# A change to a kernel

A Trainium2 kernel in raw Bass. Each change is traced through the code before it is run; then its result is given, and at the end why.

## The inputs

From the reference program:

~~~python
kernel_name = 'mk_flamingo_gated_d1_seqx_r8_f01f62'
~~~

The reference program's inputs, by name, type and shape:

~~~text
x: float32 [4, 256, 256]
fside_BxS2xS2_0: float32 [4, 256, 256]
ctx_1024: float32 [4, 256, 128]
g_xattn: float32 [1]
g_ffn: float32 [1]
L0_ffn_expert_wealth: float32 [8]
L0_ffn_conf_W: float32 [8, 256]
L0_ffn_conf_b: float32 [8]
L0_ffn_base_gate: float32 [256, 896]
L0_ffn_base_up: float32 [256, 896]
L0_ffn_base_down: float32 [896, 256]
L0_ffn_gate_A: float32 [8, 256, 64]
L0_ffn_gate_B: float32 [8, 64, 896]
L0_ffn_up_A: float32 [8, 256, 64]
L0_ffn_up_B: float32 [8, 64, 896]
L0_ffn_down_A: float32 [8, 896, 64]
L0_ffn_down_B: float32 [8, 64, 256]
~~~

## The kernel

This version passes the check below. Parts that the changes do not touch are left out, as marked.

~~~python
from contextlib import ExitStack
import concourse.bass as bass
from concourse import mybir
ALU = mybir.AluOpType
ACT = mybir.ActivationFunctionType
F32 = mybir.dt.float32
F32R = mybir.dt.float32r
I32 = mybir.dt.int32
U32 = mybir.dt.uint32
BF16 = mybir.dt.bfloat16
AX_X = mybir.AxisListType.X
P = 128
# ... lines 13 to 17 left out
GE = 2
# ... lines 19 to 32 left out
def build(nc, x, fside, ctxw, g_xattn, g_ffn, wealth, conf_W, conf_b,
          base_gate, base_up, base_down, gate_A, gate_B, up_A, up_B, down_A, down_B, xn, gun, yg, out):
    NB, S, H = x.shape
    I2 = ctxw.shape[2]
    E, _, R = gate_A.shape
    I = base_gate.shape[1]
    ER = E * R
    SCALING = 16.0 / 64.0
    TB = S // P
    NT = NB * TB
    HC, EC, IC = H // P, ER // P, I // P
    IH = I // 2
    K = 2
    NG = K * NT
    PAIRS = NG * P
    G = E // GE
    GR = GE * R
    PT = pair_tiles(PAIRS, G)
    assert yg.shape[0] == PAIRS + PT * P and GR == P and NG * P == 2 * NB * S
    assert PT % 2 == 1
    LATE = 2
    assert TB == 2 and HC == 2 and I2 == P and ER == 512 and IH <= 512 and fside.shape[1] == S
    stack = ExitStack()
    with stack:
# ... lines 57 to 62 left out
        xs_all = sb("x_resid", [P, NT, H])
# ... lines 64 to 67 left out
        WdA_hi = sb("WdA_hi", [P, IC, E, R], F32R)
        WdA_lo = sb("WdA_lo", [P, IC, E, R], F32R)
# ... lines 70 to 73 left out
        dest = sb("dest", [P, PT], I32)
        tok = sb("tok", [P, PT], I32)
        mask = sb("mask", [P, G, GE])
        share = sb("share", [P, K, NT])
        warm = sb("warm", [P, 1])
        gates = sb("gates", [P, 2])
        latew = sb("latew", [P, LATE])
# ... lines 81 to 86 left out
        with part1:
            def s1(name, shape, dt=F32):
                return sb(name, shape, dt, part1)
            bst = s1("bst", [P, NT, 6])
            mv = s1("mv", [P, NT, 2])
            rstd = s1("rstd", [P, NT])
# ... lines 93 to 108 left out
            bst2 = s1("bst2", [P, NT, 6])
            mv2 = s1("mv2", [P, NT, 2])
            rstd2 = s1("rstd2", [P, NT])
# ... lines 112 to 117 left out
            bids = s1("bids", [P, NT, E])
            eq = s1("eq", [P, NT, E])
            pick = s1("pick", [P, K, NT, E])
# ... lines 121 to 135 left out
            slot = s1("slot", [P, NG, G])
# ... lines 137 to 149 left out
            best = s1("best", [P, 2, NT])
            key = s1("key", [P, NT])
            tiebreak = s1("tiebreak", [P, E])
            dif = s1("dif", [P, NT])
# ... lines 154 to 168 left out
            with quant:
# ... lines 170 to 173 left out
                lates = sb("lates", [P, NG, LATE], F32, quant)
                lateb = sb("lateb", [P, NG, 3, LATE], BF16, quant)
        part2 = ExitStack()
        with part2:
            def s2(name, shape, dt=F32):
                return sb(name, shape, dt, part2)
            xin = s2("xin", [P, H])
# ... lines 181 to 188 stand in the diff
            hbuf = s2("hbuf", [P, I])
            hT_hi = s2("hT_hi", [P, IC, P], F32R)
            hT_lo = s2("hT_lo", [P, IC, P], F32R)
            zb = s2("zb", [P, GE, R])
            zT_hi = s2("zT_hi", [P, P], F32R)
            zT_lo = s2("zT_lo", [P, P], F32R)
            yb = s2("yb", [P, H])
            nil = raw[:, 0, 0:H]
            icount = raw[:, 2:4, :].rearrange("p a w -> p (a w)")[:, 0:NT * P].bitcast(I32)
            latet = s2("latet", [P, LATE])
            onehot = s2("onehot", [P, LATE, NT * P], F32R)
# ... lines 200 to 206 left out
        with part3:
            yr = sb("yr", [P, K, NT, H], F32, part3)
            y_hi = sb("y_hi", [P, LATE, H], F32R, part3)
            y_lo = sb("y_lo", [P, LATE, H], F32R, part3)
# ... lines 211 to 214 left out
        with psum:
# ... lines 216 to 219 left out
            pX = ps("pX", [P, 512], F32, psum)
# ... lines 221 to 241 left out
        s_conf, s_resid, s_wlo2 = sem("s_conf"), sem("s_resid"), sem("s_wlo2")
# ... lines 243 to 253 left out
        s_xT, s_xhi, s_xlo = sem("s_xT"), sem("s_xhi"), sem("s_xlo")
        s_A, s_xac, s_xaT, s_xahi, s_xalo = sem("s_A"), sem("s_xac"), sem("s_xaT"), sem("s_xahi"), sem("s_xalo")
        s_g, s_u, s_silu, s_h = sem("s_g"), sem("s_u"), sem("s_silu"), sem("s_h")
# ... lines 257 to 263 left out
        s_prep, d_nil, s_onehot = sem("s_prep"), sem("d_nil"), sem("s_onehot")
# ... lines 265 to 275 left out
        for gu, w in enumerate((base_gate, base_up)):
            for c in range(HC):
                add_rows(w[c * P:(c + 1) * P, :], Wbase_hi[:, gu, c, :], Wbase_lo[:, gu, c, :])
        for c in range(HC):
            for gu, w in enumerate((gate_A, up_A)):
                add([(view(len(chunks)).rearrange("p (e r) -> p e r", e=E), w[:, c * P:(c + 1) * P, :].rearrange("e h r -> h e r"))],
                    WA_hi[:, c, gu].rearrange("p g r -> p (g r)"), WA_lo[:, c, gu].rearrange("p g r -> p (g r)"), ER)
        CH_A = len(chunks)
        for gu, w in enumerate((gate_B, up_B)):
            for g in range(G):
                add_rows(w[GE * g:GE * (g + 1)].rearrange("e r i -> (e r) i"), WB[:, gu, GE * g, :], WB[:, gu, GE * g + 1, :])
        CH_B = len(chunks)
        for c in range(IC):
# ... lines 289 to 294 left out
        CH_1 = len(chunks)
        for c0 in range(0, IC, 2):
            c1 = min(c0 + 2, IC)
# ... lines 298 to 301 left out
        NCH = len(chunks)
        landed = []
        for n in range(NCH):
            landed.append((landed[n - RING] if n >= RING else 0) + 16 * len(chunks[n][0]))
        PRE = NT - 2
        def results(b, k):
            g0 = (k * NT + TB * b) * P
            return yg[g0:g0 + TB * P, :].rearrange("(t p) h -> p t h", p=P)
# ... lines 310 to 315 left out
        def is_mixed(j):
            return isinstance(j, int) and j < G
# ... lines 318 to 332 left out
        def h_bank(i):
            return pT[:, i, 0:512 if i == 0 else (IC - 4) * P]
        block = stack.enter_context(nc.Block())
        @block.sync
        def _(sp):
# ... lines 338 to 342 left out
            for n, (moves, _, _, _) in enumerate(chunks):
                if n >= RING:
                    sp.wait_ge(s_wlo, min(n - RING + 1, CH_1))
                for dst, src in moves:
                    sp.dma_start(dst, src).then_inc(d_raw[n % RING], 16)
            sp.wait_ge(s_u, PT)
            sp.wait_ge(s_g, PT)
            sp.wait_ge(d_nil, 16 * LATE)
            sp.wait_ge(d_y, 16 * (PT - LATE))
# ... lines 352 to 360 left out
        def _(pool):
# ... lines 362 to 368 left out
            g.affine_select(out=ident[:, :], in_=ident[:, :], compare_op=ALU.not_equal, fill=1.0, base=0,
                            pattern=[[-1, P]], channel_multiplier=1).then_inc(s_ident, 1)
# ... lines 371 to 374 left out
            g.affine_select(out=before[:, :], in_=before[:, :], compare_op=ALU.is_ge, fill=0.0, base=-1,
                            pattern=[[1, P]], channel_multiplier=-1).then_inc(s_before, 1)
# ... lines 377 to 381 left out
            g.iota(icol[:, :], pattern=[[1, P]], base=0, channel_multiplier=0).then_inc(s_iota, 1)
            g.iota(irow[:, :], pattern=[[1, 1]], base=0, channel_multiplier=1).then_inc(s_iota, 1)
            g.iota(ipad[:, :], pattern=[[P, PT]], base=PAIRS, channel_multiplier=1).then_inc(s_iota, 1)
            def split_lo(n):
# ... lines 386 to 390 left out
                g.tensor_tensor(lo, src, hi, ALU.subtract).then_inc(s_wlo, 1)
# ... lines 392 to 444 left out
            def gather(j):
                if j:
                    pool.wait_ge(s_xT, j)
                g.indirect_dma_start(out=xin[:, :], out_offset=None, in_=xn,
                                     in_offset=bass.IndirectOffsetOnAxis(ap=tok[:, j:j + 1], axis=0)).then_inc(d_xin, 16)
            def gather_base(j):
# ... lines 451 to 453 left out
                g.indirect_dma_start(out=bin_[:, (j + 1) % 2].rearrange("p a i -> p (a i)"), out_offset=None, in_=gun,
                                     in_offset=bass.IndirectOffsetOnAxis(ap=tok[:, j:j + 1], axis=0)).then_inc(d_bin[j % 2], 16)
            def scatter(j):
                pool.wait_ge(s_yc, j + 1)
                g.indirect_dma_start(out=yg, out_offset=bass.IndirectOffsetOnAxis(ap=dest[:, j:j + 1], axis=0),
                                     in_=yb[:, :], in_offset=None).then_inc(d_y, 16)
            pool.wait_ge(s_plan, 1)
            pool.wait_ge(d_xn, 16 * NB)
            pool.wait_ge(s_share, 3)
# ... lines 463 to 468 stand in the diff
                if g >= 2:
                    pool.wait_ge(s_turned, 2 * (g - 1))
                nc.gpsimd.tensor_copy(held_B[:, g % 2], pair_B(g, 0)).then_inc(s_held, 1)
            pool.wait_ge(s_direct, 1)
            gather_base(1)
            pool.wait_ge(s_direct, 2)
# ... lines 475 to 504 stand in the diff
                    late_onehot(j - 8)
            for b in range(NB):
                pool.wait_ge(s_out1, TB * (b + 1))
                pool.wait_ge(s_second, b + 1)
# ... lines 509 to 511 left out
        def _(act):
# ... lines 513 to 519 left out
            def split(count, end=CH_1):
                for _ in range(count):
# ... lines 522 to 529 left out
                    a.copy(hi, src).then_inc(s_whi, 1)
# ... lines 531 to 557 left out
            def w_row(b):
# ... lines 559 to 561 left out
                a.copy(rowb[:, 0, :], A[4 + b][:, 0:S]).then_inc(s_wrow, 1)
            def c_row(b):
# ... lines 564 to 566 left out
                a.copy(rowb[:, 1, :], A[4 + b][:, 0:S]).then_inc(s_crow, 1)
# ... lines 568 to 581 left out
            def resid(b):
                act.wait_ge(s_x2, TB * (b + 1))
                a.copy(xs_all[:, TB * b:TB * (b + 1), :].rearrange("p t h -> p (t h)"), A[b][:, :]).then_inc(s_resid, 1)
            def x2_hi(b):
                act.wait_ge(s_x2Tp, b + 1)
                a.dma_start(xn[b * S:(b + 1) * S, :].rearrange("(t p) h -> p t h", p=P), q1[:, b, 0:2, :]).then_inc(d_xn, 16)
                a.copy(x2T_hi[:, b].rearrange("p c s -> p (c s)"), A[4 + b][:, :]).then_inc(s_x2hi, 1)
            def unit_out(u):
                t, gu, i = unit_of(u)
# ... lines 591 to 596 left out
                a.copy(brow[:, k % 3, i * IH:(i + 1) * IH], unit_bank(u)[:, 0:IH]).then_inc(s_copied, 1)
                if i == 1:
                    act.wait_ge(s_copied, u + 1)
                    a.dma_start(gun[t * P:(t + 1) * P, gu * I:(gu + 1) * I], brow[:, k % 3, :]).then_inc(d_bn[k % 3], 16)
# ... lines 601 to 681 left out
            act.wait_ge(s_plan, 1)
            act.wait_ge(d_xn, 16 * NB)
            act.wait_ge(s_share, 3)
            def x_hi(j):
                act.wait_ge(s_xT, j + 1)
# ... lines 687 to 692 stand in the diff
                if not (isinstance(j, int) and j == 0):
                    act.wait_ge(s_xaT, j)
                if is_mixed(j):
                    for e in range(GE):
                        ins = a.activation(xa[:, :, e, :], pX[:, H:2 * H].rearrange("p (a e r) -> p a e r", a=2, e=GE)[:, :, e, :],
                                           ACT.Copy, scale=mask[:, j, e:e + 1])
                else:
# ... lines 700 to 711 stand in the diff
                return act.value_load(eid[0:1, at(j)], min_val=0, max_val=E - 1)
            def down_A_expert(j, i, e):
                if isinstance(j, int) and j == 0:
                    act.wait_ge(s_wlo, CH_DA)
                else:
                    act.wait_ge(s_down, j)
                to, w = ((Wd_hi, WdA_hi), (Wd_lo, WdA_lo))[i]
                a.copy(to[:, :, H:down_cols(j)], w[:, :, at(e, GE if is_mixed(j) else 1), :].rearrange("p c a r -> p c (a r)")).then_inc(s_Wd, 1)
            def silu(j):
                act.wait_ge(s_gadd, j)
                a.activation(gb[:, :], gb[:, :], ACT.Silu).then_inc(s_silu, 1)
            def h_hi(j, i, first=False):
                act.wait_ge(s_hT, 2 * j + i + 1)
                if i == 0 and not first:
                    act.wait_ge(s_down, j)
                a.copy(hT_hi[:, h_chunks(i), :].rearrange("p c q -> p (c q)"), h_bank(i)).then_inc(s_hhi, 1)
            def z_out(j, first=False, bank=pY[:, H:H + GR]):
                act.wait_ge(s_down, j + 1)
                if not first:
                    act.wait_ge(s_zT, j)
                if is_mixed(j):
                    for e in range(GE):
                        ins = a.activation(zb[:, e, :], bank[:, e * R:(e + 1) * R], ACT.Copy, scale=mask[:, j, e:e + 1])
                else:
                    ins = a.activation(zb[:, :, :], bank[:, 0:R].unsqueeze(1).to_broadcast([P, GE, R]), ACT.Copy, scale=SCALING)
                ins.then_inc(s_zc, 1)
            def z_hi(j, first=False):
                act.wait_ge(s_zT, j + 1)
                if not first:
                    act.wait_ge(s_y, j)
                a.copy(zT_hi[:, :], z_bank(j)).then_inc(s_zhi, 1)
            def y_out(j, first=False):
                act.wait_ge(s_y, j + 1)
# ... lines 745 to 776 stand in the diff
                if isinstance(j, int) and j == G - 1:
# ... lines 778 to 784 stand in the diff
                a.copy(pair_B(g, 0)[R:P, gu], pair_B(g, 1)[0:R, gu]).then_inc(s_crossed, 1)
            def cross_dB():
                act.wait_ge(s_held, G + 1)
                act.wait_ge(s_y, G)
                a.copy(pair_dB(0)[R:P], pair_dB(1)[0:R]).then_inc(s_crossed, 1)
            x_hi(0)
            unit_out(27)
# ... lines 792 to 816 stand in the diff
                act.wait_ge(s_latew, 1)
                a.activation(y_hi[:, i, :], source, ACT.Copy, scale=latew[:, i:i + 1]).then_inc(s_yhi, 1)
            def second_rows(b):
                act.wait_ge(d_rows[b][1], 16)
# ... lines 821 to 823 left out
            z_hi(PT - 2)
            h_hi(PT - 1, 0)
            h_hi(PT - 1, 1)
            second_rows(0)
            z_out(PT - 1, bank=pU[:, 0, 0:R])
            second_rows(1)
            late_hi(PT - 2, pY[:, 0:H])
            z_hi(PT - 1)
# ... lines 832 to 835 left out
        def _(dve):
# ... lines 837 to 863 left out
            def x_norm(b):
                dve.wait_ge(s_rstd, b + 1)
                for t in range(TB * b, TB * (b + 1)):
                    v.tensor_scalar(q1[:, b, t % TB, :], xs_all[:, t, :], mv[:, t, 0:1], rstd[:, t:t + 1],
                                    ALU.subtract, ALU.mult).then_inc(s_xn, 1)
# ... lines 869 to 941 left out
            def x1_norm(b):
                dve.wait_ge(s_rstd2, b + 1)
                for t in range(TB * b, TB * (b + 1)):
                    v.tensor_scalar(q1[:, b, t % TB, :], A[b][:, t % TB * H:(t % TB + 1) * H], mv2[:, t, 0:1], rstd2[:, t:t + 1],
                                    ALU.subtract, ALU.mult).then_inc(s_x2, 1)
            def x2_lo(b):
                dve.wait_ge(s_x2hi, b + 1)
                v.tensor_tensor(x2T_lo[:, b].rearrange("p c s -> p (c s)"), A[4 + b][:, :],
                                x2T_hi[:, b].rearrange("p c s -> p (c s)"), ALU.subtract).then_inc(s_x2lo, 1)
            def cW_out():
# ... lines 952 to 954 left out
                v.tensor_tensor(cWT_lo[:, :, :], pc, cWT_hi[:, :, :], ALU.subtract).then_inc(s_cWT, 1)
# ... lines 956 to 1014 left out
            def row(r):
                return rows[:, r, :].unsqueeze(1).to_broadcast([P, NT, E])
            def per_tile(ap):
                return ap.unsqueeze(2).to_broadcast([P, NT, E])
            dve.wait_ge(s_conf, 1)
            dve.wait_ge(d_small, 32)
            v.tensor_tensor(bids[:, :, :], A[1][:, 0:NT * E].rearrange("p (t e) -> p t e", t=NT), row(0), ALU.add).then_inc(s_logit, 1)
            dve.wait_ge(s_sig, 1)
            dve.wait_ge(s_tiebreak, E)
            tiebreak_b = tiebreak[:, :].unsqueeze(1).to_broadcast([P, NT, E])
            link(v.tensor_tensor(bids[:, :, :], bids[:, :, :], row(1), ALU.mult))
            for k in range(K):
# ... lines 1027 to 1034 left out
                else:
                    v.tensor_tensor(dif[:, :], best[:, 0, :], best[:, 1, :], ALU.subtract).then_inc(s_dif, 1)
# ... lines 1037 to 1052 left out
            link(v.tensor_scalar(tiles[:, :, :], tiles[:, :, :], ROUND, ROUND, ALU.add, ALU.subtract))
# ... lines 1054 to 1057 left out
            v.tensor_tensor(less[:, :], lead[:, :], csum[:, 0, G:2 * G], ALU.subtract)
# ... lines 1059 to 1065 left out
            v.tensor_tensor(slot[:, :, :], ends[:, :, 0].unsqueeze(1).to_broadcast([P, NG, G]), gp[:, :, :], ALU.mult)
            link(v.tensor_reduce(placef[:, :], place[:, :, :], AX_X, ALU.add))
            v.tensor_reduce(slotf[:, :], slot[:, :, :], AX_X, ALU.add)
            link(v.tensor_scalar(step[:, :], placef[:, :], 1.0 / P, 0.5 / P - 0.5, ALU.mult, ALU.add))
            link(v.tensor_scalar(step[:, :], step[:, :], ROUND, ROUND, ALU.add, ALU.subtract))
# ... lines 1071 to 1077 left out
            link(v.scalar_tensor_tensor(out=slotf[:, :], in0=step[:, :], scalar=0.0, in1=slotf[:, :], op0=ALU.is_gt, op1=ALU.subtract))
            link(v.scalar_tensor_tensor(out=slotf[:, :], in0=mixed[:, :], scalar=BIGSLOT, in1=slotf[:, :], op0=ALU.mult, op1=ALU.subtract))
# ... lines 1080 to 1099 left out
            link(v.tensor_tensor(destf[:, :], destf[:, :], sorted_[:, 3, :], ALU.subtract))
            link(v.tensor_copy(dest[:, :], destf[:, :]))
            v.tensor_scalar(tok[:, :], dest[:, :], NT * P - 1, None, ALU.bitwise_and).then_inc(s_plan, 1)
# ... lines 1103 to 1105 left out
            link(v.tensor_tensor(lates[:, :, :], attile[:, :, PT - LATE:PT],
                                 share[:, :, :].rearrange("p k t -> p (k t)").unsqueeze(2).to_broadcast([P, NG, LATE]), ALU.mult))
            for i in range(3):
                ins = v.tensor_copy(lateb[:, :, i, :], lates[:, :, :])
                if i < 2:
                    link(ins)
                    link(v.tensor_tensor(lates[:, :, :], lates[:, :, :], lateb[:, :, i, :], ALU.subtract))
                else:
                    ins.then_inc(s_lateb, 1)
            def split_lo(n):
# ... lines 1116 to 1121 left out
                v.tensor_tensor(lo, src, hi, ALU.subtract).then_inc(s_wlo, 1)
            for n in range(CH_P, CH_1 - 1):
                split_lo(n)
            dve.wait_ge(s_latep, 1)
            v.tensor_reduce(latew[:, :], A[6][:, 256:256 + 3 * LATE].rearrange("p (a i) -> p i a", a=3), AX_X, ALU.add).then_inc(s_latew, 1)
            dve.wait_ge(s_plan, 1)
            dve.wait_ge(s_share, 3)
            dve.wait_ge(d_xn, 16 * NB)
            def x_lo(j):
                dve.wait_ge(s_xhi, j + 1)
                first = isinstance(j, int) and j == 0
# ... lines 1133 to 1142 stand in the diff
                dve.wait_ge(s_g, j + 1)
                dve.wait_ge(d_bin[slot], 8 * j + (0, 8)[slot])
                dve.wait_ge(s_h, j)
                v.tensor_tensor(halves(gb[:, :]), pG[:, :, 0:IH], halves(bin_[:, 1 - slot, 0, :]), ALU.add).then_inc(s_gadd, 1)
            def u_add(j, slot):
                dve.wait_ge(s_u, j + 1)
                dve.wait_ge(s_hT, 2 * j)
                v.tensor_tensor(halves(hbuf[:, :]), pU[:, :, 0:IH], halves(bin_[:, 1 - slot, 1, :]), ALU.add).then_inc(s_uadd, 1)
# ... lines 1151 to 1153 left out
                v.tensor_tensor(hbuf[:, :], hbuf[:, :], gb[:, :], ALU.mult).then_inc(s_h, 1)
            def h_lo(j, i):
                dve.wait_ge(s_hhi, 2 * j + i + 1)
                v.tensor_tensor(hT_lo[:, h_chunks(i), :].rearrange("p c q -> p (c q)"), h_bank(i),
                                hT_hi[:, h_chunks(i), :].rearrange("p c q -> p (c q)"), ALU.subtract).then_inc(s_hlo, 1)
# ... lines 1159 to 1177 stand in the diff
                if isinstance(j, int) and j == G - 3:
                    turn_B(0, 0)
                    turn_B(0, 1)
                if isinstance(j, int) and j == G - 2:
                    turn_B(1, 0)
                    turn_B(1, 1)
                    turn_B(2, 0)
                if isinstance(j, int) and j == G - 1:
                    turn_B(3, 1)
                if isinstance(j, int) and j == G + 1:
                    turn_dB()
            def late_lo(n):
                _, hi, lo, width = chunks[n]
                dve.wait_ge(s_whi, n + 1)
                v.tensor_tensor(lo, raw[:, n % RING, 0:width].rearrange("p (c h) -> p c h", h=H), hi, ALU.subtract).then_inc(s_wlo2, 1)
            dve.wait_ge(s_resid, NB)
            def turn_B(g, gu):
                dve.wait_ge(s_crossed, 2 * g + gu + 1)
                v.tensor_copy(pair_B(g, 1)[0:R, gu], held_B[R:P, g % 2, gu]).then_inc(s_turned, 1)
            def turn_dB():
# ... lines 1198 to 1220 stand in the diff
                v.scalar_tensor_tensor(out=y_lo[:, i, :], in0=source, scalar=latew[:, i:i + 1], in1=y_hi[:, i, :],
                                       op0=ALU.mult, op1=ALU.subtract).then_inc(s_ylo, 1)
            def first_rows(b):
                dve.wait_ge(d_rows[b][0], 16)
                for t in range(TB * b, TB * (b + 1)):
# ... lines 1226 to 1228 left out
            h_lo(PT - 1, 0)
            h_lo(PT - 1, 1)
# ... lines 1231 to 1244 left out
        def _(pe):
# ... lines 1246 to 1348 left out
            def direct(gu):
                for c in range(HC):
                    ins = split_product([(pG, pU)[gu][:, i, 0:IH] for i in range(2)], x0_hi[:, c, :], x0_lo[:, c, :],
                                        [Wbase_hi[:, gu, c, i * IH:(i + 1) * IH] for i in range(2)],
                                        [Wbase_lo[:, gu, c, i * IH:(i + 1) * IH] for i in range(2)], False, c == HC - 1)
                ins.then_inc(s_direct, 1)
            def unit(u):
                t, gu, i = unit_of(u)
# ... lines 1357 to 1363 left out
                for c in range(HC):
                    if t == 0:
                        pe.wait_ge(s_wlo, 2 * (gu * HC + c) + i + 1)
                    ins = split_product([unit_bank(u)[:, 0:IH]], x2T_hi[:, b, c, q], x2T_lo[:, b, c, q],
                                        [Wbase_hi[:, gu, c, i * IH:(i + 1) * IH]], [Wbase_lo[:, gu, c, i * IH:(i + 1) * IH]],
                                        c == 0, c == HC - 1)
                ins.then_inc(s_made, 1)
            def base(t):
# ... lines 1372 to 1465 left out
            for g in range(NG):
                ins = m.matmul(A[6][:, 256:256 + 3 * LATE], atrow[:, g, :], lateb[:, g].rearrange("p a i -> p (a i)"),
                               start=(g == 0), stop=(g == NG - 1))
            ins.then_inc(s_latep, 1)
            experts = [GE * j for j in range(G)]
            def next_expert():
                j = len(experts)
                if j < PT:
# ... lines 1474 to 1486 stand in the diff
                for c in range(HC):
                    wsl = [w[:, c].rearrange("p a g (b r) -> p a (g b) r", b=GE)[:, :, at(e, n), :].rearrange("p a b r -> p a (b r)")
                           for w in (WA_hi, WA_lo)]
                    ins = split_product([to], x_hi[:, c, :], x_lo[:, c, :], [wsl[0]], [wsl[1]], c == 0, c == HC - 1)
                ins.then_inc(s_A, 1)
            def xa_T(j):
                pe.wait_ge(s_xac, j + 1)
                for gu in range(2):
                    ins = m.transpose(pX[:, H + gu * P:H + (gu + 1) * P], xa[:, gu].rearrange("p e r -> p (e r)"), ident[:, :])
                ins.then_inc(s_xaT, 1)
            def expand_B(j, gu, i, e, first=False):
                if i == 0:
                    pe.wait_ge(s_xalo, j + 1)
                    if first:
                        pe.wait_ge(s_wlo, CH_B)
                        pe.wait_ge(s_copied, 4 * NT - 1)
                    elif isinstance(j, int) and j == 1:
                        pe.wait_ge((s_silu, s_h)[gu], 1)
                    else:
                        pe.wait_ge((s_gadd, s_uadd)[gu], j - 1)
# ... lines 1507 to 1513 stand in the diff
                    wsl = WB[:, gu, at(e), cols].rearrange("p a w -> p (a w)")
                    m.matmul(to, x_hi, wsl, start=True, stop=False, skip_group_check=True)
                    ins = m.matmul(to, x_lo, wsl, start=False, stop=True, skip_group_check=True)
                if i == 1:
                    ins.then_inc((s_g, s_u)[gu], 1)
            def h_T(j, i, first=False):
                if i == 0:
                    pe.wait_ge(s_h, j + 1)
                if not first:
                    pe.wait_ge(s_hlo, 2 * j - 1 + i)
                for c in range(IC)[h_chunks(i)]:
                    ins = m.transpose(pT[:, i, (c % 4) * P:(c % 4 + 1) * P], hbuf[:, c * P:(c + 1) * P], ident[:, :])
                ins.then_inc(s_hT, 1)
            def down_products(j, chunks_, first=False):
                if chunks_[0] == 0:
                    pe.wait_ge(s_Wd, 2 * (j + 1))
                    if first:
                        pe.wait_ge(s_wlo2, NCH - CH_1)
                    else:
                        pe.wait_ge(s_yc, j)
                        pe.wait_ge(s_zc, j)
                w = down_cols(j)
                for c in chunks_:
                    if c in (0, 4):
                        pe.wait_ge(s_hlo, 2 * j + 1 + c // 4)
                    ins = split_product([pY[:, 0:w]], hT_hi[:, c, :], hT_lo[:, c, :],
                                        [Wd_hi[:, c, 0:w]], [Wd_lo[:, c, 0:w]], c == 0, c == IC - 1)
                if c == IC - 1:
                    ins.then_inc(s_down, 1)
            def z_T(j):
                pe.wait_ge(s_zc, j + 1)
                own = isinstance(j, int) and j == PT - 1
                m.matmul(z_bank(j), zb[:, :, :].rearrange("p e r -> p (e r)"), ident[:, :], start=own, stop=own,
                         is_transpose=True, skip_group_check=True).then_inc(s_zT, 1)
            def last_down_A(e):
# ... lines 1549 to 1551 left out
                for i in range(2):
                    for c in range(IC):
# ... lines 1554 to 1556 left out
                for c in range(IC):
                    ins = m.matmul(pU[:, 0, 0:R], hT_lo[:, c, :], wsl[0][:, c, :], start=False, stop=(c == IC - 1),
                                   skip_group_check=True)
                ins.then_inc(s_down, 1)
            def last_down(chunks_):
                pe.wait_ge(s_gadd, PT - 1)
                for c in chunks_:
                    split_product([pG[:, 0, 0:H]], hT_hi[:, c, :], hT_lo[:, c, :],
                                  [Wd_hi[:, c, 0:H]], [Wd_lo[:, c, 0:H]], c == 0, c == IC - 1)
            def down_B_products(j, e, to=pY[:, 0:H]):
                pe.wait_ge(s_zlo, j + 1)
                if isinstance(j, int) and j == G:
                    pe.wait_ge(s_turned, 2 * G + 1)
                if is_mixed(j):
                    ins = split_product([to], zT_hi[:, :], zT_lo[:, :], [WdB[:, e, :]], [WdB[:, e + 1, :]], False, True)
                else:
                    wsl = WdB[:, at(e), :].rearrange("p a w -> p (a w)")
# ... lines 1574 to 1606 stand in the diff
            project_A(0, experts[0])
            unit(28)
            xa_T(0)
            unit(29)
            unit(30)
            x_T(1)
            unit(4 * NT - 1)
            project_A(1, experts[1])
# ... lines 1615 to 1628 stand in the diff
            down_B_products(PT - 2, experts[PT - 2])
            last_down_A(experts[PT - 1])
            last_down(range(0, 4))
            z_T(PT - 1)
            last_down(range(4, IC))
            down_B_products(PT - 1, experts[PT - 1], pG[:, 0, 0:H])
            pe.wait_ge(s_onehot, LATE)
            for i in range(LATE):
                pe.wait_ge(s_ylo, i + 1)
                for b in range(NB):
                    for y in (y_hi, y_lo):
                        for t in range(TB):
                            q = (TB * b + t) * P
                            ins = m.matmul(late_bank(b)[:, t * H:(t + 1) * H], onehot[:, i, q:q + P], y[:, i, :],
                                           start=(i == 0 and t == 0 and y is y_hi), stop=(i == LATE - 1), skip_group_check=True)
                    if i == LATE - 1:
# ... lines 1645 to 1669 left out
~~~

## The check

Each version is built for the chip and then run in the instruction-level simulator with its race detector on. The run must end, and the outputs must be finite and agree with the reference within bounds. A version can fail by a data race, a semaphore race, a deadlock, NaN or inf, wrong values, a read of memory that it has not written, or a refusal by the build. The simulator fills memory that was never written with NaN and refuses most reads of bytes that still belong to an earlier tile.

## Change 1, to the kernel above

~~~diff
--- before.py
+++ after.py
@@ -181,8 +181,8 @@
             xT_hi = s2("xT_hi", [P, HC, P], F32R)
             xT_lo = s2("xT_lo", [P, HC, P], F32R)
             xa = s2("xa", [P, 2, GE, R])
-            xaT_hi = s2("xaT_hi", [P, 2, P], F32R)
-            xaT_lo = s2("xaT_lo", [P, 2, P], F32R)
+            xaT_hi = s2("xaT_hi", [P, 2, 2, P], F32R)
+            xaT_lo = s2("xaT_lo", [P, 2, 2, P], F32R)
             Wd_hi = s2("Wd_hi", [P, IC, H + GR], F32R)
             Wd_lo = s2("Wd_lo", [P, IC, H + GR], F32R)
             gb = s2("gb", [P, I])
@@ -463,6 +463,18 @@
             gather(0)
             gather(1)
             gather(2)
+            def late_prep():
+                pool.wait_ge(s_wlo2, NCH - CH_1)
+                g.memset(nil[:, :], 0.0).then_inc(s_prep, 1)
+                g.iota(icount[:, :], pattern=[[1, NT * P]], base=0, channel_multiplier=0).then_inc(s_prep, 1)
+                g.tensor_copy(latet[:, :], tok[:, PT - LATE:PT]).then_inc(s_prep, 1)
+            def late_rows():
+                pool.wait_ge(s_prep, 1)
+                for i in range(LATE):
+                    g.indirect_dma_start(out=yg, out_offset=bass.IndirectOffsetOnAxis(ap=dest[:, PT - LATE + i:PT - LATE + i + 1], axis=0),
+                                         in_=nil[:, :], in_offset=None).then_inc(d_nil, 16)
+            gather(3)
+            late_prep()
             for i in range(3):
                 pool.wait_ge(d_bn[i], 16 * len(range(i, 2 * NT, 3)))
             def hold_B(g):
@@ -475,30 +487,22 @@
             hold_B(0)
             gather_base(2)
             hold_B(1)
-            def late_rows():
-                pool.wait_ge(s_wlo2, NCH - CH_1)
-                g.memset(nil[:, :], 0.0).then_inc(s_prep, 1)
-                g.iota(icount[:, :], pattern=[[1, NT * P]], base=0, channel_multiplier=0).then_inc(s_prep, 1)
-                g.tensor_copy(latet[:, :], tok[:, PT - LATE:PT]).then_inc(s_prep, 1)
-                pool.wait_ge(s_prep, 1)
-                for i in range(LATE):
-                    g.indirect_dma_start(out=yg, out_offset=bass.IndirectOffsetOnAxis(ap=dest[:, PT - LATE + i:PT - LATE + i + 1], axis=0),
-                                         in_=nil[:, :], in_offset=None).then_inc(d_nil, 16)
             def late_onehot(i):
                 pool.wait_ge(s_prep, 3)
                 g.tensor_scalar(onehot[:, i, :], icount[:, :], latet[:, i:i + 1], None, ALU.is_equal).then_inc(s_onehot, 1)
             for j in range(3, PT + 4 - LATE):
-                if j < PT:
-                    gather(j)
+                if j + 1 < PT:
+                    gather(j + 1)
+                if j == 3:
+                    late_rows()
+                if j >= 4:
+                    scatter(j - 4)
                 if j - 1 < G:
                     hold_B(j - 1)
-                if j >= 4:
-                    scatter(j - 4)
                 if j < PT:
                     gather_base(j)
                 if j == G + 2:
                     g.tensor_copy(held_dB, pair_dB(0)).then_inc(s_held, 1)
-                    late_rows()
                 if j == 8:
                     pool.wait_ge(s_turned, 2 * G + 1)
                 if 8 <= j < 8 + LATE:
@@ -687,6 +691,7 @@
                 first = isinstance(j, int) and j == 0
                 if not first:
                     act.wait_ge(s_A, j)
+                    act.wait_ge(s_xaT, j)
                 a.copy((x0_hi if first else xT_hi[:, :, :]).rearrange("p c q -> p (c q)"), pX[:, 0:H]).then_inc(s_xhi, 1)
             def xa_out(j):
                 act.wait_ge(s_A, j + 1)
@@ -700,12 +705,12 @@
                     ins = a.activation(xa[:, :, :, :], pX[:, H:H + P].rearrange("p (a r) -> p a r", a=2).unsqueeze(2).to_broadcast([P, 2, GE, R]),
                                        ACT.Copy, scale=SCALING)
                 ins.then_inc(s_xac, 1)
-            def xa_hi(j, first=False):
+            def xa_hi(j, slot):
                 act.wait_ge(s_xaT, j + 1)
-                if not first:
-                    act.wait_ge(s_g, j)
-                    act.wait_ge(s_u, j)
-                a.copy(xaT_hi[:, :, :].rearrange("p a q -> p (a q)"), pX[:, H:H + 2 * P]).then_inc(s_xahi, 1)
+                if not (isinstance(j, int) and j < 2):
+                    act.wait_ge(s_g, j - 1)
+                    act.wait_ge(s_u, j - 1)
+                a.copy(xaT_hi[:, slot].rearrange("p a q -> p (a q)"), pX[:, H:H + 2 * P]).then_inc(s_xahi, 1)
             def expert(j):
                 if is_mixed(j):
                     return GE * j
@@ -745,32 +750,27 @@
                 if not first:
                     act.wait_ge(d_y, 16 * j)
                 a.copy(yb[:, :], pY[:, 0:H]).then_inc(s_yc, 1)
-            def tile(j, back2=True, back3=True, last=False):
+            def tile(j, slot, back3=True, ahead=2):
+                if ahead >= 2:
+                    x_hi(j + 2)
+                if ahead >= 1:
+                    xa_hi(j + 1, 1 - slot)
+                z_hi(j - 2, not back3)
+                h_hi(j - 1, 0)
                 e = expert(j - 1)
                 down_A_expert(j - 1, 0, e)
-                if back2:
-                    z_hi(j - 2, not back3)
+                down_A_expert(j - 1, 1, e)
+                y_out(j - 2, not back3)
+                h_hi(j - 1, 1)
                 if isinstance(j, int) and j == G - 2:
                     cross_B(1, 0)
                 if isinstance(j, int) and j == G - 1:
                     cross_B(2, 1)
-                if not last:
-                    x_hi(j + 1)
-                h_hi(j - 1, 0, not back2)
-                down_A_expert(j - 1, 1, e)
-                if back2:
-                    y_out(j - 2, not back3)
-                h_hi(j - 1, 1)
-                if not last:
-                    xa_out(j + 1)
                 silu(j)
                 if isinstance(j, int) and j == G - 1:
                     cross_B(3, 0)
-                if not last:
-                    xa_hi(j + 1)
-                if isinstance(j, int) and j == G - 3:
-                    cross_B(0, 0)
-                    cross_B(0, 1)
+                if ahead >= 2:
+                    xa_out(j + 2)
                 if isinstance(j, int) and j == G - 2:
                     cross_B(1, 1)
                     cross_B(2, 0)
@@ -778,7 +778,20 @@
                     cross_B(3, 1)
                 if isinstance(j, int) and j == G + 1:
                     cross_dB()
-                z_out(j - 1, not back2)
+                z_out(j - 1)
+            def tile_1():
+                e = expert(0)
+                down_A_expert(0, 0, e)
+                x_hi(3)
+                xa_hi(2, 0)
+                h_hi(0, 0, True)
+                down_A_expert(0, 1, e)
+                h_hi(0, 1)
+                silu(1)
+                xa_out(3)
+                cross_B(0, 0)
+                cross_B(0, 1)
+                z_out(0, True)
             def cross_B(g, gu):
                 act.wait_ge(s_held, g + 1)
                 act.wait_ge((s_g, s_u)[gu], g + 1)
@@ -792,25 +805,30 @@
             xa_out(0)
             unit_out(28)
             split(1)
-            xa_hi(0, first=True)
+            xa_hi(0, 0)
             unit_out(29)
             unit_out(30)
             x_hi(1)
             unit_out(4 * NT - 1)
             xa_out(1)
             split(NCH - CH_1, NCH)
-            xa_hi(1)
+            x_hi(2)
+            xa_hi(1, 1)
             a.activation(warm[:, :], gates[:, 0:1], ACT.Silu).then_inc(s_warm, 1)
             for i in range(3):
                 act.wait_ge(d_bn[i], 16 * len(range(i, 2 * NT, 3)))
             act.wait_ge(s_direct, 1)
             a.activation(gb[:, :].rearrange("p (a i) -> p a i", a=2), pG[:, :, 0:IH], ACT.Silu).then_inc(s_silu, 1)
-            tile(1, back2=False)
+            xa_out(2)
+            tile_1()
             for j in range(2, G + 2):
-                tile(j, back3=(j > 2))
-            with act.Fori(G + 2, PT - 1) as j:
-                tile(j)
-            tile(PT - 1, last=True)
+                tile(j, j % 2, back3=(j > 2))
+            with act.Fori(G + 2, PT - 3, 2) as j:
+                tile(j, 0)
+                tile(j + 1, 1)
+            tile(PT - 3, (PT - 3) % 2)
+            tile(PT - 2, (PT - 2) % 2, ahead=1)
+            tile(PT - 1, (PT - 1) % 2, ahead=0)
             def late_hi(j, source):
                 i = j - (PT - LATE)
                 act.wait_ge(s_y, j + 1)
@@ -1133,10 +1151,10 @@
                 x_hi, x_lo_ = (x0_hi, x0_lo) if first else (xT_hi[:, :, :], xT_lo[:, :, :])
                 v.tensor_tensor(x_lo_.rearrange("p c q -> p (c q)"), pX[:, 0:H], x_hi.rearrange("p c q -> p (c q)"),
                                 ALU.subtract).then_inc(s_xlo, 1)
-            def xa_lo(j):
+            def xa_lo(j, slot):
                 dve.wait_ge(s_xahi, j + 1)
-                v.tensor_tensor(xaT_lo[:, :, :].rearrange("p a q -> p (a q)"), pX[:, H:H + 2 * P],
-                                xaT_hi[:, :, :].rearrange("p a q -> p (a q)"), ALU.subtract).then_inc(s_xalo, 1)
+                v.tensor_tensor(xaT_lo[:, slot].rearrange("p a q -> p (a q)"), pX[:, H:H + 2 * P],
+                                xaT_hi[:, slot].rearrange("p a q -> p (a q)"), ALU.subtract).then_inc(s_xalo, 1)
             def halves(ap):
                 return ap.rearrange("p (a i) -> p a i", a=2)
             def g_add(j, slot):
@@ -1159,19 +1177,20 @@
             def z_lo(j):
                 dve.wait_ge(s_zhi, j + 1)
                 v.tensor_tensor(zT_lo[:, :], z_bank(j), zT_hi[:, :], ALU.subtract).then_inc(s_zlo, 1)
-            def tile(j, slot, back2=True, last=False):
+            def tile(j, slot, ahead=2):
+                back2 = not (isinstance(j, int) and j == 1)
+                if ahead >= 2:
+                    x_lo(j + 2)
                 if back2:
                     z_lo(j - 2)
-                if isinstance(j, int) and j == G - 1:
-                    turn_B(2, 1)
-                if not last:
-                    x_lo(j + 1)
+                if ahead >= 1:
+                    xa_lo(j + 1, 1 - slot)
                 h_lo(j - 1, 0)
                 g_add(j, slot)
                 h_lo(j - 1, 1)
+                if isinstance(j, int) and j == G - 1:
+                    turn_B(2, 1)
                 u_add(j, slot)
-                if not last:
-                    xa_lo(j + 1)
                 if isinstance(j, int) and j == G - 1:
                     turn_B(3, 0)
                 h_mul(j)
@@ -1198,23 +1217,26 @@
                 dve.wait_ge(s_crossed, 2 * G + 1)
                 v.tensor_copy(pair_dB(1)[0:R], held_dB[R:P]).then_inc(s_turned, 1)
             x_lo(0)
-            xa_lo(0)
+            xa_lo(0, 0)
             split_lo(CH_1 - 1)
             x_lo(1)
             for n in range(CH_1, NCH):
                 late_lo(n)
-            xa_lo(1)
+            x_lo(2)
+            xa_lo(1, 1)
             for i in range(3):
                 dve.wait_ge(d_bn[i], 16 * len(range(i, 2 * NT, 3)))
             dve.wait_ge(s_direct, 2)
             dve.wait_ge(s_silu, 1)
             v.tensor_tensor(halves(hbuf[:, :]), pU[:, :, 0:IH], halves(gb[:, :]), ALU.mult).then_inc(s_h, 1)
             for j in range(1, G + 2):
-                tile(j, j % 2, back2=(j > 1))
-            with dve.Fori(G + 2, PT - 2, 2) as j:
+                tile(j, j % 2)
+            with dve.Fori(G + 2, PT - 3, 2) as j:
                 tile(j, 0)
                 tile(j + 1, 1)
-            tile(PT - 1, (PT - 1) % 2, last=True)
+            tile(PT - 3, (PT - 3) % 2)
+            tile(PT - 2, (PT - 2) % 2, ahead=1)
+            tile(PT - 1, (PT - 1) % 2, ahead=0)
             def late_lo_rows(j, source):
                 i = j - (PT - LATE)
                 dve.wait_ge(s_yhi, i + 1)
@@ -1474,13 +1496,17 @@
                     experts.append(pe.value_load(eid[0:1, j:j + 1], min_val=0, max_val=E - 1))
             def x_T(j):
                 pe.wait_ge(d_xin, 16 * (j + 1))
-                if not (isinstance(j, int) and j == 0):
-                    pe.wait_ge(s_xalo, j)
+                if j == 1:
+                    pe.wait_ge(s_xalo, 1)
+                if j:
+                    pe.wait_ge(s_xac, j)
                 for c in range(HC):
                     ins = m.transpose(pX[:, c * P:(c + 1) * P], xin[:, c * P:(c + 1) * P], ident[:, :])
                 ins.then_inc(s_xT, 1)
             def project_A(j, e):
                 pe.wait_ge(s_xlo, j + 1)
+                if j:
+                    pe.wait_ge(s_xalo, j)
                 n = GE if is_mixed(j) else 1
                 to = pX[:, H:H + n * P].rearrange("p (a r) -> p a r", a=2)
                 x_hi, x_lo = (x0_hi, x0_lo) if isinstance(j, int) and j == 0 else (xT_hi, xT_lo)
@@ -1507,7 +1533,7 @@
                     if isinstance(j, int) and j == G:
                         pe.wait_ge(s_turned, 2 * G - 1 + gu)
                 to, cols = (pG, pU)[gu][:, i, 0:IH], slice(i * IH, (i + 1) * IH)
-                x_hi, x_lo = xaT_hi[:, gu, :], xaT_lo[:, gu, :]
+                x_hi, x_lo = xaT_hi[:, j % 2, gu, :], xaT_lo[:, j % 2, gu, :]
                 if is_mixed(j):
                     ins = split_product([to], x_hi, x_lo, [WB[:, gu, e, cols]], [WB[:, gu, e + 1, cols]], True, not first)
                 else:
@@ -1574,33 +1600,37 @@
                     m.matmul(to, zT_hi[:, :], wsl, start=False, stop=False, skip_group_check=True)
                     ins = m.matmul(to, zT_lo[:, :], wsl, start=False, stop=True, skip_group_check=True)
                 ins.then_inc(s_y, 1)
-            def tile(j, back2=True, last=False):
+            def tile(j, ahead=2):
                 e = experts[j]
-                gate_first = True
-                expand_B(j, 0, 0, e)
-                if not last:
-                    x_T(j + 1)
-                if back2:
-                    z_T(j - 2)
-                if gate_first:
-                    expand_B(j, 0, 1, e)
-                h_T(j - 1, 0, not back2)
-                expand_B(j, 1, 0, e)
-                if not gate_first:
-                    expand_B(j, 1, 1, e)
-                h_T(j - 1, 1, not back2)
-                if back2:
-                    down_B_products(j - 2, experts[j - 2])
-                expand_B(j, 1 if gate_first else 0, 1, e)
-                if not last:
-                    project_A(j + 1, experts[j + 1])
-                down_products(j - 1, range(0, 3), not back2)
-                if not last:
+                if ahead >= 2:
+                    x_T(j + 2)
+                if ahead >= 1:
                     xa_T(j + 1)
-                down_products(j - 1, range(3, 5), not back2)
-                if j >= 2:
-                    next_expert()
-                down_products(j - 1, range(5, IC), not back2)
+                h_T(j - 1, 0)
+                h_T(j - 1, 1)
+                z_T(j - 2)
+                for gu in range(2):
+                    for i in range(2):
+                        expand_B(j, gu, i, e)
+                down_B_products(j - 2, experts[j - 2])
+                if ahead >= 2:
+                    project_A(j + 2, experts[j + 2])
+                down_products(j - 1, range(0, 5))
+                next_expert()
+                down_products(j - 1, range(5, IC))
+            def tile_1():
+                expand_B(1, 0, 0, experts[1])
+                expand_B(1, 0, 1, experts[1])
+                x_T(3)
+                xa_T(2)
+                expand_B(1, 1, 0, experts[1])
+                expand_B(1, 1, 1, experts[1])
+                h_T(0, 0, True)
+                h_T(0, 1, True)
+                project_A(3, experts[3])
+                down_products(0, range(0, 5), True)
+                next_expert()
+                down_products(0, range(5, IC), True)
             x_T(0)
             unit(27)
             pe.wait_ge(s_wlo, CH_A)
@@ -1615,14 +1645,17 @@
             for gu in range(2):
                 for i in range(2):
                     expand_B(0, gu, i, experts[0], True)
+            x_T(2)
             xa_T(1)
             pe.wait_ge(s_copied, 4 * NT)
             direct(0)
+            project_A(2, experts[2])
             direct(1)
-            tile(1, back2=False)
-            for j in range(2, PT - 1):
+            tile_1()
+            for j in range(2, PT - 2):
                 tile(j)
-            tile(PT - 1, last=True)
+            tile(PT - 2, ahead=1)
+            tile(PT - 1, ahead=0)
             z_T(PT - 2)
             h_T(PT - 1, 0)
             h_T(PT - 1, 1)
~~~

### Trace

1. The hunks, in order.
- `xaT_hi`/`xaT_lo` become `[P, 2, 2, P]`, 1 KiB more per partition each; later part2 tensors move up.
- Pool: `late_prep` (`nil`, `icount`, `latet`, `s_prep`) moves before the `d_bn` waits, behind a new `gather(3)`. `late_rows` moves to j == 3, the loop gathers j+1, and scatter precedes `hold_B`.
- ACT: `x_hi` gains a wait on `s_xaT`; `xa_hi` gets a slot and looser waits; `tile` is reordered two ahead; `tile_1`, a prologue and a Fori of step 2 are new.
- DVE: `xa_lo` gets a slot; the tile works two ahead; the Fori bound is PT-3.
- PE: new waits in `x_T` and `project_A`, index `j % 2` in `expand_B`, new `tile`, `tile_1` and prologue.

2. Constants: ER = 512 and GR = P with GE = 2 give R = 64, E = 8, G = 4. H = 256. Unit 31 follows unit 30 as `4 * NT - 1`, so NT = 8. PT is odd. `pX` is 512 fp32, one bank: x in 0:256, A or xa transposes in 256:512. Growth is 2 KiB; the total cannot be formed.

3. Slots of xaT. `xa_hi(j + 1, 1 - slot)` with slot = j % 2 writes slot (j+1) % 2, and PE reads `xaT_hi[:, j % 2, gu, :]`. The slot's previous reader is `expand_B(j-1)`. `xa_hi(j+1)` waits `s_g` >= j and `s_u` >= j, which are reached when `expand_B(j-1)` ends. For tiles 0 and 1 the slots are fresh. The lo half follows `s_xahi`. In the Fori from 6, j is even, so slots 0 and 1 match. PT-3 is even, so the loop covers 6 to PT-4, followed by PT-3, PT-2, PT-1. Every tile occurs once.

4. Can PE write `pX` under a reader? `x_T(j+2)` waits `s_xac` >= j+2, so `xa_out(j+1)` is done. `project_A(j+1)` had already waited `s_xlo` >= j+2 and `s_xalo` >= j+1, so `x_lo(j+1)` and `xa_lo(j)` are done. `xa_T(j+1)` follows at once. ACT `x_hi(j+2)` waits `s_xT` >= j+3 and the new `s_xaT` >= j+2, so both writes are finished. `project_A(j+2)` waits `s_xlo` >= j+3 and `s_xalo` >= j+2, behind all four readers. Prologue: `x_T(1)` waits `s_xalo` >= 1, `x_T(2)` waits `s_xac` >= 2, and `project_A(2)` waits xlo 3 and xalo 2. No PE write meets a reader.

5. Can ACT and DVE be in `pX` together? After `x_hi(j+2)`, ACT goes on to `xa_hi(j+1)`, reading columns 256:512. DVE `x_lo(j+2)` waits only `s_xhi` and reads 0:256. Nothing orders these two reads. The Trainium skill on PSUM says reads against reads by two engines in one bank and quadrant raise a collision on the chip. The bytes are disjoint and neither operation writes PSUM, so as memory accesses they do not race. Whether the check counts two reads as a bank conflict is not settled by printed lines. The passing kernel's old order kept these reads apart through `x_T`'s wait on `s_xalo`. This stays an open risk.

6. Buffers under x. `x_hi(j+2)` overwrites `xT_hi` after `s_A` >= j+2, so `project_A(j+1)` has read it. `xT_lo` follows `s_xhi`. `xa_out(j+2)` writes `xa` after `s_xaT` >= j+2, so `xa_T(j+1)` has read it. `gather(j+1)` waits `s_xT` >= j+1, so `xin` is free.

7. Start-up as a cycle hunt. PE runs `expand_B(0)`, `x_T(2)`, `xa_T(1)`. ACT runs the late split, `x_hi(2)`, `xa_hi(1,1)`; DVE runs `late_lo`, `x_lo(2)`, `xa_lo(1,1)`. PE `direct(0)` and `project_A(2)` need only those. Pool `gather(3)` waits xT 3, then `s_wlo2`, which DVE reaches without Pool's later work. ACT then does the direct SiLU and `xa_out(2)`. PE `tile_1`: `expand_B(1)`, `x_T(3)` (xac 3), `xa_T(2)`, `h_T(0)`, `project_A(3)`. ACT's `x_hi(3)`, `xa_hi(2,0)`, `h_hi(0,0,True)` match. No cycle.

8. Middle trip, j = 8. PE: `x_T(10)` needs xac 10 from ACT tile 7; `h_T(7)` needs `s_h` 8 from DVE tile 7; `z_T(6)` needs zc 7; `expand_B(8)` needs gadd 7. Then `z_hi(6)`, `z_lo(6)`, `down_B_products(6)` reach `s_y` 7, which frees `y_out(6)` and `down_products(7)`. `g_add(8)` uses `s_g` 9, `silu(8)` follows, and `xa_out(10)` uses `s_A` 11. All go forward. In the last trips `ahead=1` drops the work for tile j+2 and `ahead=0` drops that for tile j+1 too, on all three engines.

9. Pool against crossings. Iteration 3: `gather(4)` needs `x_T(3)` in tile_1; `hold_B(2)` needs turned 2, from DVE tile 1. Iteration 4: `scatter(0)` needs `y_out(0)` of ACT tile 2, before which no crossing needs `s_held` 4; `hold_B(3)` then needs turned 4 from DVE tile 2. ACT tile 3 reaches `cross_B(3,0)` later. Crossings remain (0,0),(0,1),(1,0),(1,1),(2,0),(2,1),(3,0),(3,1), matching `2 * g + gu + 1`. `held_dB` at iteration 6 needs scatter(2) from tile 4, and `cross_dB` is in tile 5. Closed.

10. Experts. The list starts with 4 entries; `tile_1` uses `experts[3]` and appends index 4; `tile(2)` uses index 4 and appends 5. Each index exists when used.

11. Early `late_prep`. `nil` and `icount` lie in `raw`; `s_wlo2` >= NCH - CH_1 puts them after ACT and DVE reads of the late chunks. `latet` is a part2 tensor now written before Pool's `d_bn` waits. Could it overlap `brow`, whose DMAs may still be reading? `brow`'s allocation is left out. `gather(3)` orders it after PE's units through `s_xT` 3, and `s_wlo2` puts it after `latew`; only those DMAs stay open. `late_rows` waits `s_prep` >= 1, and its rows belong to the last two tiles, distinct from the scatters; its reader side still waits `d_nil`.

12. The z path. `z_T(j-2)` now follows both `h_T`; `z_hi` waits zT j-1 and `s_y` j-2, `z_lo` follows, and `down_B_products` waits zlo. Accumulation order within each product is unchanged, and the cross-tile values are the same.

13. Weighing: every write to `pX`, xaT, xT and xa is ordered, and the schedule has no cycle. The riskiest new access is `xa_hi(j+1)` on ACT beside `x_lo(j+2)` on DVE in one bank. PE writes are closed off by `act.wait_ge(s_xaT, j)` and `pe.wait_ge(s_xalo, j)`, leaving reads only. If the check treats those as a conflict, the failure is a data race; the `latet` placement is a smaller risk of the same kind. The forecast is a pass, with moderate confidence.

Verdict before the run: it passes the check (chance of passing: 62 in 100).

### Result

The version failed with a data race.

~~~text
PsumBankConflict: PSUM bank conflict (core 0): DVE READ(pX) and the earlier Activation READ(pX) both use PSUM bank 7, partitions 0-31, and nothing orders them: the earlier instruction is Activation instruction #186 and engine DVE is only synchronized with Activation instructions through #185.
Prior Instruction I-936 : ACT TensorCopy wait:S[s_xaT]>=2 out=[dt.float32r@xaT_hi_set+256:[[512, 128], [1, 256]]] in=[dt.float32@pX_set+256:[[512, 128], [1, 256]]]  update:S[s_xahi]++1
Current Instruction I-1896 : DVE TensorTensor wait:S[s_xhi]>=3 out=[dt.float32r@xT_lo_set:[[256, 128], [1, 256]]] in=[dt.float32@pX_set:[[512, 128], [1, 256]], dt.float32r@xT_hi_set:[[256, 128], [1, 256]]] op=AluOpType.subtract  update:S[s_xlo]++1
~~~

## Trying a fix

Step 5 found this pair and left it open. Activation instruction #186 is `xa_hi(1, 1)`; the DVE read waiting `s_xhi` >= 3 is `x_lo(2)`. Both read `pX`, bank 7. `tile` and `tile_1` repeat the pair, so ACT must wait for `s_xlo` at all three places.

~~~diff
--- before.py
+++ after.py
@@ -754,4 +754,5 @@
                 if ahead >= 2:
                     x_hi(j + 2)
+                    act.wait_ge(s_xlo, j + 3)
                 if ahead >= 1:
                     xa_hi(j + 1, 1 - slot)
@@ -784,4 +785,5 @@
                 down_A_expert(0, 0, e)
                 x_hi(3)
+                act.wait_ge(s_xlo, 4)
                 xa_hi(2, 0)
                 h_hi(0, 0, True)
@@ -814,4 +816,5 @@
             split(NCH - CH_1, NCH)
             x_hi(2)
+            act.wait_ge(s_xlo, 3)
             xa_hi(1, 1)
             a.activation(warm[:, :], gates[:, 0:1], ACT.Silu).then_inc(s_warm, 1)
~~~

Each `xa_hi` now starts after the `x_lo` that shares `pX`; `xa_lo` already follows `s_xahi`. DVE reaches `x_lo(j + 2)` using only earlier ACT work, so no cycle appears. The largest count is PT, at `tile(PT - 3)`; inside `xa_hi` the wait would have asked for PT + 1. The moved `late_prep` and the left-out `z_bank` may still hide a second fault, which keeps the odds below certainty. Chance of passing: 80 in 100.

The patched version failed with a data race.

~~~text
RaceCondition: Single-core race (core 0)
WRITE(latet) without proper synchronization with prior op READ(brow) that updates d_bn0 to 96, but this WRITE only waited on d_bn0 >= 80. The prior op is SDMA packets on HWDGE queue of Activation (qActDynamicHW) engines 0,1,2,3,4,5,6,7,8,9,10,11,12,13,14,15 (#32 on engine 0).
Prior Instruction I-918 : ACT DMACopy wait:S[s_copied]>=32 out=[dt.float32@base_products_set+1606528:[[1792, 128], [1, 896]]] in=[dt.float32@brow_set:[[2688, 128], [1, 896]]] queue=qActDynamicHW mode=Copy oob_is_err=True cce_op=AluOpType.bypass single_packet=False ant_dge_precooked=True  update:S[d_bn0]+=16
Current Instruction I-323 :  PL TensorCopy out=[dt.float32@latet_set:[[2, 128], [1, 2]]] in=[dt.int32@tok_set+17:[[19, 128], [1, 2]]]  update:S[s_prep]++1
~~~

### A second try, on top of the first

The first cause held and its fault no longer shows; a second one, hidden by it, now does. The prior DMA is ACT's last `unit_out`: unit 31 gives `s_copied` >= 32, reads `brow[:, 0, :]` and lifts `d_bn[0]` to 96. With NT = 8, `len(range(0, 16, 3))` is 6, so 96 is the full count, while Pool is known to have seen only 80. The current write is the `latet` copy, whose bytes lie over `brow`. The change moved it, inside `late_prep`, ahead of Pool's `d_bn` loop; step 11 named this risk. Its write must follow all three counts. Moving that copy alone just behind the loop supplies this; `nil` and `icount` lie in `raw` and stay early. The first reader, `late_onehot`, still waits for `s_prep` >= 3.

~~~diff
--- before.py
+++ after.py
@@ -468,5 +468,4 @@
                 g.memset(nil[:, :], 0.0).then_inc(s_prep, 1)
                 g.iota(icount[:, :], pattern=[[1, NT * P]], base=0, channel_multiplier=0).then_inc(s_prep, 1)
-                g.tensor_copy(latet[:, :], tok[:, PT - LATE:PT]).then_inc(s_prep, 1)
             def late_rows():
                 pool.wait_ge(s_prep, 1)
@@ -478,4 +477,5 @@
             for i in range(3):
                 pool.wait_ge(d_bn[i], 16 * len(range(i, 2 * NT, 3)))
+            g.tensor_copy(latet[:, :], tok[:, PT - LATE:PT]).then_inc(s_prep, 1)
             def hold_B(g):
                 if g >= 2:
~~~

The copy now follows the waits for 96, 80 and 80 on `d_bn`, so no read of `brow` is open. `s_prep` still totals 3, with `memset` first, and `late_rows` still needs 1. The enlarged `xaT_lo` ends at least the 21504 bytes of `Wd_hi` and `Wd_lo` before `latet`, while `brow` spans 10752, so that pair cannot meet. Later tiles have likely not all run yet, so a further fault remains possible. Chance of passing: 80 in 100.

The patched version passed the check.

The last run bears out both causes: neither the bank conflict nor the `latet` race remains, though the patched version was not run on a chip. The patch cures both faults by real ordering. It gives up the overlap of `xa_hi(j + 1)` with `x_lo(j + 2)` and the early place of the `latet` copy; the rest of `late_prep` stays early. No run tested the three `s_xlo` waits one by one. The second try says that the copy must follow all three counts; the message asks only for `d_bn[0]`, and the other two waits come with the new place. Its byte distances assume that part2's tensors lie in the order of their `s2` calls, which the printed lines do not show.

## Why change 1 failed

Two rules decide the case. ACT and DVE may not use one PSUM bank and quadrant unordered, even when both only read; the Trainium skill's PSUM page and the first message state it. Before the change, `x_T(j + 1)` waited for `s_xalo` >= j+1, which put `x_lo(j + 1)` behind `xa_hi(j)`, and `project_A` put each `x_lo` ahead of the next `xa_hi`.

The second rule is that an engine's write to reused SBUF bytes must follow the completion of every DMA that still reads them. The old `late_rows` met it because it ran after Pool's `d_bn` loop.

A chip would be harmed if the reads overlap: the page reports ScalarE-read with VectorE-read colliding on 20 of 20 executes, on disjoint columns too, mostly with wrong data.

The trace in hindsight. Step 5 found the right pair, then left it open: "Whether the check counts two reads as a bank conflict is not settled by printed lines." Step 13 turned that into a pass through "leaving reads only". Step 5 had itself stated that two such reads collide on the chip, so the missing order between them was a fault to count, not a risk to leave open.

Step 11 asked the right question about `latet` and `brow`, and found that "only those DMAs stay open". The printed lines leave out `brow`'s allocation, so they do not show that the two overlap; the second message does. With the overlap undecided, the copy should have kept the `d_bn` waits ahead of it, yet step 13 called it "a smaller risk" and forecast a pass. The second run showed it to be a real fault, hidden until the first was mended. Step 4's ordering of the PE writes holds on recount.

To carry over. When a pipeline is run further ahead through a shared PSUM bank, list every PE, ACT and DVE access to that bank, reads included. Any two on different engines that touch the same quadrant need an order, directly or through other waits, whatever columns they touch. When a write is moved ahead of a wait, check which DMAs that wait had closed on the bytes it reuses.
